# A change to a kernel

A Trainium2 kernel in raw Bass. Each change is traced through the code before it is run; then its result is given, and at the end why.

## The inputs

The reference program's inputs, by name, type and shape:

~~~text
x: float32 [10000, 768]
src: int32 [12500]
dst: int32 [12500]
L0_gnn_norm_g: float32 [768]
L0_gnn_norm_b: float32 [768]
L0_gnn_W1: float32 [768, 768]
L0_gnn_a_src1: float32 [4, 192]
L0_gnn_a_dst1: float32 [4, 192]
L0_gnn_b1: float32 [768]
L0_gnn_W2: float32 [768, 192]
L0_gnn_a_src2: float32 [2, 96]
L0_gnn_a_dst2: float32 [2, 96]
L0_gnn_b2: float32 [192]
L0_gnn_Wu: float32 [960, 768]
L0_gnn_bu: float32 [768]
L1_gnn_W_fc: float32 [64, 64]
L1_gnn_attn_l: float32 [12, 64]
L1_gnn_attn_r: float32 [12, 64]
L1_gnn_W_res: float32 [64, 64]
L2_gnn_W: float32 [768, 768]
L2_gnn_b: float32 [768]
L3_gnn_W1: float32 [768, 768]
L3_gnn_b1: float32 [768]
L3_gnn_W2: float32 [768, 768]
L3_gnn_b2: float32 [768]
~~~

## The kernel

This version passes the check below. Parts that the changes do not touch are left out, as marked.

~~~python
import concourse.bass as bass
from concourse import mybir
from concourse.alu_op_type import AluOpType as ALU
from contextlib import ExitStack
F32 = mybir.dt.float32
F32R = mybir.dt.float32r
BF16 = mybir.dt.bfloat16
I32 = mybir.dt.int32
ACT = mybir.ActivationFunctionType
AX = mybir.AxisListType
P = 128
N = 10000
E = 12500
D = 768
NT = (N + P - 1) // P
LAST_ROWS = N - (NT - 1) * P
GROUP = 4
NC = -(-E // (P * GROUP)) * GROUP
# ... lines 19 to 24 left out
EPS = 1e-5
SLOPE = 0.2
KC = D // P
# ... lines 28 to 30 left out
UNROLL = 4
# ... lines 32 to 34 left out
HB, HX, HC = 198, 196, 10
C1 = 4 * HB
# ... lines 37 to 40 left out
AT_A, AT_B = 98, 138
assert EP * EC == E and NT % UNROLL == 3
class Count:
# ... lines 44 to 49 left out
    def link(self, eng, ins):
        self.n += 1
        ins.then_inc(self.sem, 1)
        eng.wait_ge(self.sem, self.base + self.n)
# ... lines 54 to 92 left out
def tile_rows(ap, t):
    if isinstance(t, int):
        return ap[t * P:t * P + rows_of(t), :]
# ... lines 96 to 101 stand in the diff
    sc1 = dram("sc1", (N, 10))
    h2 = dram("h2", (N, HX))
    out2 = dram("out2", (N, 192))
    u = dram("u", (N, CU))
    x1 = dram("x1", (N, D + 25))
    sc3 = dram("sc3", (N, 25))
    packed2 = dram("packed2", ((NC + 2) * P, 2))
    sources = dram("sources", (NT * P, 1))
    x2 = dram("x2", (2 * N, D))
    x3 = dram("x3", (2 * N, D))
    with ExitStack() as ctx:
        def sb(name, shape, dt=F32):
            return ctx.enter_context(nc.sbuf_tensor(name, shape, dt))
        g = {
            "iota": sb("iota", [P, P]), "ident": sb("ident", [P, P]), "upper": sb("upper", [P, P]),
            "ones": sb("ones", [P, P]), "last_lane": sb("last_lane", [P, 1]), "eps": sb("eps", [P, 1]),
            "own": sb("own", [P, NT]), "dinv": sb("dinv", [P, NT]), "own1": sb("own1", [P, NT]),
            "has_own": sb("has_own", [P, NT]), "has_in": sb("has_in", [P, NT]),
# ... lines 120 to 123 left out
            "one_i": sb("one_i", [P, NT], I32), "sq": sb("sq", [P, NT]), "deg": sb("deg", [P, NT]), "deg_eps": sb("deg_eps", [P, NT]),
            "src2_i": sb("src2_i", [P, NC], I32), "put2_i": sb("put2_i", [P, NC], I32),
            "seg_end2": sb("seg_end2", [P, NC]), "carry_end2": sb("carry_end2", [P, NC]),
            "same_f": sb("same_f", [NC, H_MAX * P]), "same_b": sb("same_b", [NC, H_MAX * P]),
            "cont_f": sb("cont_f", [NC, P]), "cont_b": sb("cont_b", [NC, P]),
# ... lines 129 to 135 stand in the diff
                return mid.enter_context(nc.sbuf_tensor(name, shape, dt))
            g["rows_x"] = mid_sb("rows_x", [P, SC, D + 25])
            g["alpha"], g["own_w"] = mid_sb("alpha", [P, NC, H_MAX]), mid_sb("own_w", [P, NC, H_MAX])
            update_pass(nc, g, a, u, out2, x1, sc3)
            third_layer(nc, g, x1, sc3, agg)
        g["rows"] = sb("rows", [P, S2, D])
        heads_pass(nc, g, a, x1, agg, x2[0:N, :])
# ... lines 143 to 145 left out
        conv_layer(nc, g, "cv", x2, x3[0:N, :], a["L2_gnn_W"], a["L2_gnn_b"], res=x2)
        conv_layer(nc, g, "c3a", x3, x2[0:N, :], a["L3_gnn_W1"], a["L3_gnn_b1"])
        conv_layer(nc, g, "c3b", x2, out, a["L3_gnn_W2"], a["L3_gnn_b2"], res=x3, last=True)
# ... lines 149 to 151 left out
    def to(self, t):
        while self.t < t:
            self.step(self.t)
            self.t += 1
def rest_groups(eng, g, body):
    total = eng.value_load(g["total_i"][0:1, 0:1], min_val=0, max_val=E)
    with eng.If(total > SG * GROUP * P):
        with eng.Fori(0, (NG - SG) // 2) as k:
# ... lines 160 to 166 stand in the diff
        def overlay(name, *makers):
            made, most, base = [], 0, nc.sbuf_base
# ... lines 169 to 175 left out
        T = 2 * NT
        ins = sb("ins", [P, UNROLL, D])
        xn = sb("xn", [P, 2, D])
# ... lines 179 to 186 stand in the diff
        own_e = sb("own_e", [P, NC])
        own_r = sb("own_r", [NC, P])
        pen_rf, pen_rb = sb("pen_rf", [4, NC]), sb("pen_rb", [4, NC])
        cpen_f, cpen_b = sb("cpen_f", [NC, P]), sb("cpen_b", [NC, P])
        (w1_hi, w1_lo), (ring, kept_rows, stage) = overlay(
            "a",
            lambda s: (s("w1_hi", [P, KC, C1], F32R), s("w1_lo", [P, KC, C1], F32R)),
            lambda s: (lambda r: (r[:, 0:GROUP * 2 * C1].rearrange("p (c k f) -> p c k f", c=GROUP, k=2),
                                  r[:, 0:SC * 2 * HX].rearrange("p (c k f) -> p c k f", c=SC, k=2),
                                  s("stage", [P, GROUP, 2, HX])))(s("rows", [P, SC * 2 * HX])))
        (w1, w_st), hots_, (wu_hi, wu_lo) = overlay(
# ... lines 198 to 225 left out
        def prep_tiles(s):
            return {n: s(n, shape, dt) for n, shape, dt in (
                ("hi_f", [EP, EC], F32), ("lo_f", [EP, EC], F32), ("rec", [EP, EC, 2], F32),
                ("diff", [EP, EC], F32), ("same", [EP, EC], F32), ("rank", [EP, EC], F32),
                ("rank_i", [EP, EC], I32), ("ix4", [EP, GROUP], I32), ("rec4", [EP, GROUP, 2], F32),
# ... lines 231 to 237 stand in the diff
        pt.update(prep_tiles(sb))
        pt.update(early)
        pt.update(hots_)
        b_col, g_col, b1_col, c_col = sb("b_col", [P, KC]), sb("g_col", [P, KC]), sb("b1_col", [96, 8]), sb("c_col", [96, 8])
        c_row = const[0:1, 0:D]
        b2_col, w_fc, att_t = sb("b2_col", [P, 2]), sb("w_fc", [64, 64]), sb("att_t", [64, 2, 12])
        turned_ps = ctx.enter_context(nc.psum_tensor("fr_turned_ps", [P, 8, P], F32))
        prods = [ctx.enter_context(nc.psum_tensor(f"fr_prod{i}", [P, 2, 512], F32)) for i in range(2)]
        pa = ctx.enter_context(nc.psum_tensor("fr_pa", [P, 512], F32))
        pb = ctx.enter_context(nc.psum_tensor("fr_pb", [P, 512], F32))
        HALF1 = C1 // 2
        pieces = [(0, 0, HALF1), (1, HALF1, C1)]
        loaded = [sem(f"loaded{j}") for j in range(UNROLL)]
        stored = [sem(f"stored{j}") for j in range(UNROLL)]
        built, turned, hi_done, split_done = sem("built"), sem("turned"), sem("hi_done"), sem("split_done")
        multiplied, prod_read, out_ready = sem("multiplied"), sem("prod_read"), sem("out_ready")
        spread, rooted, shifted = sem("spread"), sem("rooted"), sem("shifted")
        dve_self = sem("dve_self")
        w1_in, w2_in, small_in, wu_in = [sem(f"w1_in{s}") for s in range(KC)], sem("w2_in"), sem("small_in"), sem("wu_in")
# ... lines 257 to 259 left out
        const_ps, const_read, w1_rounded, w1_ready = sem("const_ps"), sem("const_read"), sem("w1_rounded"), sem("w1_ready")
        up_zero, v_made, v_read, wu_made, wu_rounded, wu_ready = (sem("up_zero"), sem("v_made"), sem("v_read"), sem("wu_made"),
                                                                  sem("wu_rounded"), sem("wu_ready"))
# ... lines 263 to 265 left out
        packs, slots, hots, hist, deg_done, deg_root, node_done, sc_stored = (
            sem("packs"), sem("slots"), sem("hots"), sem("hist"), sem("deg_done"), sem("deg_root"), sem("node_done"), sem("sc_stored"))
        zeros, reloaded, rows_done, rows_up, lists_done = (sem("zeros"), sem("reloaded"), sem("rows_done"), sem("rows_up"),
                                                           sem("lists_done"))
        lists_up, own_done = sem("lists_up"), sem("own_done")
# ... lines 271 to 287 left out
                self.r_fetch, self.r_copied = sem(tag + "r_fetch"), sem(tag + "r_copied")
        la, lb = Layer("a_"), Layer("b_")
# ... lines 290 to 295 stand in the diff
        def _(sp):
            sp.dma_start(pt["s_i"][:, :], a["src"].rearrange("(p c) -> p c", p=EP)).then_inc(edges_in, 16)
            sp.dma_start(pt["d_i"][:, :], a["dst"].rearrange("(p c) -> p c", p=EP)).then_inc(edges_in, 16)
            sp.dma_start(w2x[:, :, 0:192], a["L0_gnn_W2"].rearrange("(q p) c -> p q c", p=96)).then_inc(w2_in, 16)
            for s in range(KC):
                sp.dma_start(w1[:, s, :], a["L0_gnn_W1"][s * P:(s + 1) * P, :]).then_inc(w1_in[s], 16)
            with nc.allow_non_contiguous_dma(reason="small transposed loads"):
                for k, name in enumerate(("L0_gnn_a_src1", "L0_gnn_a_dst1")):
                    for h in range(4):
                        sp.dma_start(w2x[:, 2 * h:2 * h + 2, 196 + k], a[name][h, :].rearrange("(q p) -> p q", p=96)).then_inc(att1_in, 16)
# ... lines 306 to 313 stand in the diff
                    sp.wait_ge(out_ready, 2 * t + 2)
                    sp.dma_start(tile_rows(h1, t), outs[0:n, slot, :]).then_inc(stored[slot], 16)
# ... lines 316 to 326 stand in the diff
                                 zrow[0:n, 0:HALF].unsqueeze(1).to_broadcast([n, 2, HALF])).then_inc(zeros, 16)
                if T + 4 - NT <= t < T + 4:
                    n = rows_of(t - (T + 4 - NT))
                    sp.dma_start(tile_rows(x3[N:2 * N, :], t - (T + 4 - NT)).rearrange("n (a f) -> n a f", a=2),
                                 zrow[0:n, 0:HALF].unsqueeze(1).to_broadcast([n, 2, HALF])).then_inc(zeros, 16)
                if 8 <= t < 8 + NT:
                    n = rows_of(t - 8)
                    sp.dma_start(tile_rows(agg, t - 8).rearrange("n (a f) -> n a f", a=2),
                                 zrow[0:n, :].unsqueeze(1).to_broadcast([n, 2, AGG_W // 2])).then_inc(zeros, 16)
                if 0 <= t - 4 < T:
# ... lines 337 to 341 left out
            def store_scores(t):
                sp.wait_ge(out_ready, 2 * t + 2)
                sp.wait_ge(node_done, 1)
                sp.dma_start(tile_rows(sc1, t), sc_o[0:rows_of(t), t, :]).then_inc(sc_stored, 16)
# ... lines 346 to 361 left out
            sp.dma_start(pt["sd_r"][:, :, :], packed[P:P + NC * P, :].rearrange("(c j) w -> c j w", j=P)).then_inc(reloaded, 16)
# ... lines 363 to 370 left out
            sp.dma_start(pt["one_r"][:, :], sources.rearrange("(t p) w -> t (p w)", p=P)).then_inc(named_in, 16)
            sp.dma_start(pt["sd_r"][:, :, :], packed2[P:P + NC * P, :].rearrange("(c j) w -> c j w", j=P)).then_inc(reloaded2, 16)
# ... lines 373 to 382 left out
        def _(pool):
            nc.gpsimd.memset(pt["pad"][:, :], float(FAR)).then_inc(pads, 1)
            nc.gpsimd.memset(g["ident"][:, :], 0.0).then_inc(consts, 1)
            nc.gpsimd.memset(g["ones"][:, :], 1.0).then_inc(consts, 1)
# ... lines 387 to 390 left out
            nc.gpsimd.memset(g["eps"][:, :], EPS).then_inc(consts, 1)
# ... lines 392 to 402 left out
            pool.dma_start(packed.rearrange("(p c) w -> p (c w)", p=P), pt["pad"][:, :]).then_inc(padded, 16)
            pool.dma_start(packed2.rearrange("(p c) w -> p (c w)", p=P), pt["pad"][:, :]).then_inc(padded2, 16)
            pool.dma_start(sources.rearrange("(p c) w -> p (c w)", p=P), pt["pad"][:, 0:NT]).then_inc(padded3, 16)
# ... lines 406 to 428 left out
            for c in range(SC):
                pool.wait_ge(turned, AT_R2 + 4 + c)
# ... lines 431 to 456 left out
            pool.wait_ge(own_done, 1)
            nc.gpsimd.memset(gt["from_src"][:, :, :], 0.0).then_inc(la.zeroed, 1)
            nc.gpsimd.memset(gt["from_dst"][:, :, :], 0.0).then_inc(la.zeroed, 1)
# ... lines 460 to 466 stand in the diff
                nc.gpsimd.tensor_copy(gt["ixr"][:, 0, :], g["src_i"][:, bass.ds(r * GROUP + SC, GROUP)]).then_inc(sm, 1)
                nc.gpsimd.tensor_copy(gt["ixr"][:, 1, :], g["dst_i"][:, bass.ds(r * GROUP + SC, GROUP)]).then_inc(sm, 1)
# ... lines 469 to 509 left out
            for c in range(SC + 2):
                if c < SC:
                    if c >= GROUP:
                        pool.wait_ge(la.ready, 3 * (c - GROUP) + 3)
                    rows_from(h1, ring[:, c % GROUP, 0, :], g["src_i"][:, c:c + 1], la.rows_in[c % GROUP])
                    rows_from(h1, ring[:, c % GROUP, 1, :], g["dst_i"][:, c:c + 1], la.rows_in[c % GROUP])
                if c >= 2:
                    put(la, c - 2, h2, HX)
            for j in range(GROUP):
                pool.wait_ge(la.put[j], 16 * SG)
            sum_rest(la, h1, ring, h2, HX)
            nc.gpsimd.memset(kept_rows[:, :, :, :], 0.0).then_inc(lb.zeroed, 1)
# ... lines 522 to 528 stand in the diff
            pool.wait_ge(lb.scores_in, 32 * SC)
            nc.gpsimd.memset(gt["scr"][:, 1:2], 0.0).then_inc(lb.fetched, 1)
            for c in range(SC):
                put(lb, c, out2, 192)
            for j in range(GROUP):
                pool.wait_ge(lb.put[j], 16 * SG)
            sum_rest(lb, h2, stage, out2, 192)
        @block.vector
        def _(dve):
            v, n = nc.vector, [0]
            def link(made):
                n[0] += 1
                made.then_inc(dve_self, 1)
                dve.wait_ge(dve_self, n[0])
# ... lines 543 to 567 left out
            def fold_low(s):
                dve.wait_ge(w1_rounded, s + 1)
                v.scalar_tensor_tensor(w1_lo[:, s, :], w_st[:, s, :], g_col[:, s:s + 1], w1_hi[:, s, :].bitcast(F32),
                                       ALU.mult, ALU.subtract).then_inc(w1_ready, 1)
            def fold_all():
# ... lines 573 to 575 left out
                for s in range(1, KC, 2):
                    dve.wait_ge(folded, s + 1)
                    v.tensor_copy(w_st[:, s, :].rearrange("p (a f) -> p a f", a=2), prods[s % 2][:, :, 0:HALF1]).then_inc(st_dve, 1)
                    fold_low(s - 1)
                    fold_low(s)
            def fold_const():
                dve.wait_ge(col_ps, 1)
                v.tensor_copy(c_col[:, :], pa[0:96, 400:408]).then_inc(col_read, 1)
                dve.wait_ge(const_ps, 1)
                link(v.tensor_copy(const[:, 0:HALF1], pa[:, 0:HALF1]))
                link(v.tensor_copy(const[:, HALF1:C1], pb[:, 0:HALF1]))
                v.memset(scrap[:, :], 0.0).then_inc(const_read, 1)
            def stat(t):
                s2, slot = t % 2, t % UNROLL
                dve.wait_ge(loaded[slot], 16 * (t // UNROLL + 1))
                if t >= 2:
# ... lines 592 to 609 stand in the diff
                if t >= UNROLL:
                    dve.wait_ge(stored[slot], stored_by(t - UNROLL))
                o = outs[:, slot, :]
                v.tensor_tensor(o.rearrange("p (a f) -> p a f", a=2), prods[t % 2][:, :, 0:HALF1],
                                const[:, :].rearrange("p (a f) -> p a f", a=2), ALU.add).then_inc(prod_read, 1)
                dve.wait_ge(prod_read, t + 1)
                heads = o.rearrange("p (h f) -> p h f", h=4)
                v.tensor_copy(sc_o[:, t, 0:8].rearrange("p (h k) -> p h k", h=4), heads[:, :, 196:198]).then_inc(out_ready, 1)
                v.tensor_reduce(h2_o[:, slot, :], o.rearrange("p (h f) -> p f h", h=4)[:, 0:HX, :], AX.X, ALU.add).then_inc(out_ready, 1)
            def step(t):
                if t + 1 < NT:
                    stat(t + 1)
# ... lines 622 to 628 stand in the diff
            fold_all()
            bg = Steps(step)
# ... lines 631 to 634 left out
            for i in range(EC // HC):
# ... lines 636 to 644 left out
                dve.wait_ge(hots, 3 * i + 2)
                v.tensor_tensor(hi4[:, :, 1, :], hi4[:, :, 0, :], pt["same"][:, cols].unsqueeze(2).to_broadcast([EP, HC, NT]),
# ... lines 647 to 664 stand in the diff
            v.tensor_copy(sc_o[:, :, 9], g["dinv"][:, :]).then_inc(node_done, 1)
            dve.wait_ge(node_done, 1)
# ... lines 667 to 713 left out
            link(v.tensor_scalar(pt["tmp_c"][:, :], pt["dst_c"][:, :], -float(FAR), None, ALU.add))
            link(v.tensor_tensor(pt["tmp_c"][:, :], pt["tmp_c"][:, :], g["last_c"][:, :], ALU.mult))
            link(v.tensor_scalar(pt["tmp_c"][:, :], pt["tmp_c"][:, :], float(FAR), None, ALU.add))
            v.tensor_copy(g["put_i"][:, :], pt["tmp_c"][:, :]).then_inc(lists_done, 1)
# ... lines 718 to 747 left out
            for r in range(3):
                bg.to(AT_V + 2 * r + 1)
                dve.wait_ge(v_made, r + 1)
                v.tensor_copy(vb[:, :, :].rearrange("p k c -> p (k c)")[:, 512 * r:512 * r + 512], pa[:, :]).then_inc(v_read, 1)
# ... lines 752 to 756 left out
                link(v.tensor_tensor(wu[:, s, s * P:(s + 1) * P], wu[:, s, s * P:(s + 1) * P], g["ident"][:, :], ALU.add))
# ... lines 758 to 772 left out
            for s in range(KC):
                bg.to(AT_LO + s + 1)
                dve.wait_ge(wu_rounded, s + 1)
                v.tensor_tensor(wu_lo[:, s, :], wu[:, s, :], wu_hi[:, s, :].bitcast(F32), ALU.subtract).then_inc(wu_ready, 1)
# ... lines 777 to 784 left out
            link(v.tensor_scalar(pt["tmp_c"][:, :], pb[:, 128:128 + NC], float(N - FAR), None, ALU.add))
# ... lines 786 to 806 left out
            link(v.tensor_tensor(pt["tmp_c"][:, :], pt["tmp_c"][:, :], pb[:, 400:400 + NC], ALU.mult))
            link(v.tensor_scalar(pt["tmp_c"][:, :], pt["tmp_c"][:, :], float(FAR), None, ALU.add))
# ... lines 809 to 844 left out
            def weigh(l, H, ssrc, sdst, osrc, at):
# ... lines 846 to 862 left out
                v.tensor_tensor(zor, zor, top, ALU.subtract).then_inc(l.topped, 1)
# ... lines 864 to 952 left out
        def _(act):
# ... lines 954 to 959 left out
            for s in range(KC):
                act.wait_ge(w1_turned, s + 1)
                nc.scalar.activation(w1t[:, :, s * P:(s + 1) * P], (turned_ps[:, :, :], prods[0][:, :, :].rearrange("p a (b c) -> p (a b) c", b=4))[s % 2][0:96],
                                     ACT.Copy).then_inc(w1t_act, 1)
            def fold_high(s):
                act.wait_ge(st_dve if s % 2 else st_act, s // 2 + 1)
                nc.scalar.activation(w1_hi[:, s, :], w_st[:, s, :], ACT.Copy, scale=g_col[:, s:s + 1]).then_inc(w1_rounded, 1)
            def fold_all():
                act.wait_ge(small_in, 48)
                for s in range(0, KC, 2):
                    act.wait_ge(folded, s + 1)
                    nc.scalar.activation(w_st[:, s, :].rearrange("p (a f) -> p a f", a=2), prods[s % 2][:, :, 0:HALF1],
                                         ACT.Copy).then_inc(st_act, 1)
                    if s:
                        fold_high(s - 1)
                    fold_high(s)
                fold_high(KC - 1)
# ... lines 977 to 983 stand in the diff
                act.wait_ge(shifted, t + 1)
                if t >= 2:
                    act.wait_ge(turned, t - 1)
                nc.scalar.activation(xn[:, s2, :], ins[:, t % UNROLL, :], ACT.Identity, bias=shift[:, s2, :],
                                     scale=rstd[:, s2, :]).then_inc(built, 1)
            def high(t):
# ... lines 990 to 1007 stand in the diff
            fold_all()
# ... lines 1009 to 1015 stand in the diff
                nc.scalar.activation(wu_hi[:, s, :], pt["wu"][:, s, :], ACT.Copy).then_inc(wu_rounded, 1)
            def exps(l, H, at):
# ... lines 1018 to 1022 left out
            def keep(l, c, wide):
# ... lines 1024 to 1026 left out
                nc.scalar.activation(gt["sums"][:, c % GROUP, 0:wide], (pa, pb)[c % 2][:, 0:wide], ACT.Copy).then_inc(l.kept, 1)
            def keep_rest(l, wide):
                def body(r):
                    for j in range(GROUP):
                        act.wait_ge(l.r_summed, r * GROUP + (j + 1))
                        nc.scalar.activation(gt["sums"][:, j, 0:wide], (pa, pb)[j % 2][:, 0:wide], ACT.Copy).then_inc(l.r_kept, 1)
# ... lines 1033 to 1047 left out
        def _(pe):
            ident = g["ident"]
# ... lines 1050 to 1052 left out
            nc.tensor.matmul(pb[0:EP, 0:1], pt["before"][0:EP, 0:EP], last_rank, start=True, stop=True)
            nc.tensor.matmul(pb[:, 1:2], g["ones"][0:EP, :], last_rank, start=True, stop=True).then_inc(offset, 1)
            for s in range(KC):
                pe.wait_ge(w1_in[s], 16)
# ... lines 1057 to 1081 left out
            def fold_const():
                pe.wait_ge(bias_read, 1)
                for q in range(8):
                    made = nc.tensor.transpose(pa[0:96, 400 + q:401 + q], c_row[:, 96 * q:96 * q + 96], ident[0:1, 0:1])
                made.then_inc(col_ps, 1)
                pe.wait_ge(col_read, 1)
                for h in range(4):
                    for q in (2 * h, 2 * h + 1):
                        made = nc.tensor.matmul((pa, pb)[h // 2][:, HB * (h % 2):HB * (h % 2) + HB], c_col[:, q:q + 1].to_broadcast([96, P]),
                                                w2x[:, q, :], start=(q == 2 * h), stop=(q == 2 * h + 1 and h > 0), skip_group_check=True)
                    if h == 0:
                        for q in range(8):
                            made = nc.tensor.matmul(pa[:, 0:HX], b1_col[:, q:q + 1].to_broadcast([96, P]), w2x[:, q, 0:HX],
# ... lines 1095 to 1114 stand in the diff
                    pe.wait_ge(w1_ready, KC)
                if t == NT:
                    pe.wait_ge(wu_ready, KC)
                for s in range(KC):
                    for i, (l, w) in enumerate(((hi, w_hi), (hi, w_lo), (lo, w_hi))):
                        for bank, c0, c1 in pieces:
                            made = nc.tensor.matmul(prods[s2][:, bank, 0:c1 - c0], l[:, s2, s, :], w[:, s, c0:c1],
# ... lines 1122 to 1128 stand in the diff
            bg = Steps(step)
            for s in range(KC):
                fold(s)
# ... lines 1132 to 1135 left out
            for i in range(EC // HC):
                bg.to(AT_HIST + 2 * i + 2)
                pe.wait_ge(hots, 3 * (i + 1))
                for c in range(HC):
                    made = nc.tensor.matmul(pa[:, 0:2 * NT], pt["lo_hot"][:, i % 2, c * P:(c + 1) * P],
# ... lines 1141 to 1158 left out
            nc.tensor.matmul(pb[0:NC, 0:1], pt["before"][0:NC, 0:NC], pt["tot2"][:, :], start=True, stop=True)
            nc.tensor.matmul(pb[:, 1:2], g["ones"][0:NC, :], pt["tot2"][:, :], start=True, stop=True).then_inc(offset2, 1)
# ... lines 1161 to 1177 left out
            for p in range(2):
                for c in range(2):
                    made = nc.tensor.matmul((pa, pb)[p][:, 0:HALF1], b2_col[:, c:c + 1].to_broadcast([P, P]),
                                            g["w_up"][:, c, p * HALF1:(p + 1) * HALF1], start=(c == 0), stop=(c == 1))
# ... lines 1182 to 1186 left out
            nc.tensor.transpose(pb[:, 256:256 + NT], pt["one_r"][:, :], ident[0:NT, 0:NT])
            nc.tensor.transpose(pb[:, 0:NC], pt["sd_r"][:, :, 0], idn)
            nc.tensor.transpose(pb[:, 128:128 + NC], pt["sd_r"][:, :, 1], idn).then_inc(lists_up2, 1)
            bg.to(AT_L2 + 2)
            pe.wait_ge(rows_done2, 1)
# ... lines 1192 to 1197 stand in the diff
                if l is la and k == 1:
                    nc.tensor.transpose(pb[0:NC, 384:384 + P], own_e[:, :], ident[:, :])
# ... lines 1200 to 1203 left out
                nc.tensor.transpose(pb[0:NC, 256:256 + H], gt["ze_f"][0:H, :], ident[0:H, 0:H])
                nc.tensor.transpose(pb[0:NC, 288:288 + H], gt["ze_b"][0:H, :], ident[0:H, 0:H]).then_inc(l.carries_up, 1)
# ... lines 1206 to 1256 left out
def update_pass(nc, g, a, u, out2, x1, sc3):
    with ExitStack() as ctx:
        def sb(name, shape, dt=F32):
            return ctx.enter_context(nc.sbuf_tensor("up_" + name, shape, dt))
# ... lines 1261 to 1266 left out
        stats, mv = sb("stats", [P, 2, 2, 6]), sb("mv", [P, 2, 2])
        root, rstd, shift = sb("root", [P, 2, 1]), sb("rstd", [P, 2, 1]), sb("shift", [P, 2, 1])
        turned_ps = ctx.enter_context(nc.psum_tensor("up_turned_ps", [P, 2, 512], F32))
# ... lines 1270 to 1276 left out
        padded, turned, copied, multiplied, prod_read = sem("padded"), sem("turned"), sem("copied"), sem("multiplied"), sem("prod_read")
        halved, spread, rooted, shifted, parted, scored, polished = (
            sem("halved"), sem("spread"), sem("rooted"), sem("shifted"), sem("parted"), sem("scored"), sem("polished"))
# ... lines 1280 to 1294 left out
        def _(sp):
            def step(t, slot, turn):
# ... lines 1297 to 1299 left out
                if at_least(t, UNROLL):
                    sp.wait_ge(turned, t - UNROLL + 1)
                sp.dma_start(o2[0:n, slot, 0:192], tile_rows(out2, t)).then_inc(o2_in[slot], 16)
                if at_least(t, UNROLL):
                    sp.wait_ge(prod_read, t - UNROLL + 1)
# ... lines 1305 to 1307 left out
        def _(dve):
            v = nc.vector
            def end(t, slot, turn):
                s2 = slot % 2
                dve.wait_ge(u_in[slot], turn * 16 + 16)
                dve.wait_ge(multiplied, t + 1)
                v.tensor_tensor(y[:, slot, :].rearrange("p (a f) -> p a f", a=2), prods[s2][:, :, 0:HALFC],
                                ut[:, slot, :].rearrange("p (a f) -> p a f", a=2), ALU.add).then_inc(prod_read, 1)
                dve.wait_ge(prod_read, t + 1)
                v.bn_stats(stats[:, s2, 0, :], y[:, slot, 0:HALF]).then_inc(halved, 1)
                v.bn_stats(stats[:, s2, 1, :], y[:, slot, HALF:D]).then_inc(halved, 1)
                dve.wait_ge(halved, t * 2 + 2)
                v.memset(scrap[:, :], 0.0)
                v.bn_aggr(mv[:, s2, :], stats[:, s2, :, :].rearrange("p a s -> p (a s)")).then_inc(spread, 1)
            def shift_of(t, slot, turn):
                s2 = slot % 2
                dve.wait_ge(rooted, t + 1)
                if at_least(t, 1):
                    dve.wait_ge(polished, t)
                v.reciprocal(rstd[:, s2, :], root[:, s2, :]).then_inc(shifted, 1)
                dve.wait_ge(shifted, t * 2 + 1)
# ... lines 1329 to 1346 left out
        def _(act):
# ... lines 1348 to 1356 left out
            def polish(t, slot, turn):
# ... lines 1358 to 1362 left out
                nc.scalar.activation(x_o[:, slot, 0:D], y[:, slot, 0:D], ACT.Identity, bias=shift[:, s2, :],
                                     scale=rstd[:, s2, :]).then_inc(polished, 1)
# ... lines 1365 to 1392 left out
                    made = nc.tensor.transpose(turned_ps[:, slot % 2, k * P:(k + 1) * P], o2[:, slot, k * P:(k + 1) * P], g["ident"][:, :])
# ... lines 1394 to 1411 left out
def third_layer(nc, g, x1, sc3, agg):
# ... lines 1413 to 1415 left out
    with ExitStack() as ctx:
        def sb(name, shape, dt=F32):
            return ctx.enter_context(nc.sbuf_tensor("l1_" + name, shape, dt))
# ... lines 1419 to 1436 left out
        pa = ctx.enter_context(nc.psum_tensor("l1_pa", [P, 512], F32))
        pb = ctx.enter_context(nc.psum_tensor("l1_pb", [P, 512], F32))
# ... lines 1439 to 1448 left out
        cleared, rows_in, dst_in, spread, repeated = (sem("cleared"), sem("rows_in"), sem("dst_in"), sem("spread"),
# ... lines 1450 to 1463 left out
        ident = g["ident"]
# ... lines 1465 to 1523 left out
            def link(made):
                n[0] += 1
                made.then_inc(dve_self, 1)
                dve.wait_ge(dve_self, n[0])
# ... lines 1528 to 1805 left out
def heads_pass(nc, g, a, x1, agg, x2):
    H, F = 12, D
    with ExitStack() as ctx:
        def sb(name, shape, dt=F32):
            return ctx.enter_context(nc.sbuf_tensor("hds_" + name, shape, dt))
# ... lines 1811 to 1814 left out
        hi = sb("hi", [P, 2, 2 * KC, P])
        x_o = sb("x_o", [P, UNROLL, D])
        w_st = sb("w_st", [P, 2, P])
        stats, mv = sb("stats", [P, 2, 2, 6]), sb("mv", [P, 2, 2])
        root, rstd, shift = sb("root", [P, 2, 1]), sb("rstd", [P, 2, 1]), sb("shift", [P, 2, 1])
        scrap, scrap_p = sb("scrap", [P, 1]), sb("scrap_p", [P, 1])
        turned_ps = ctx.enter_context(nc.psum_tensor("hds_turned_ps", [P, 2 * KC, P], F32))
        prods = [ctx.enter_context(nc.psum_tensor(f"hds_prod{i}", [P, 2, 512], F32)) for i in range(2)]
        loaded = [sem(f"loaded{j}") for j in range(UNROLL)]
        more_in = [sem(f"more_in{j}") for j in range(UNROLL)]
        stored = [sem(f"stored{j}") for j in range(UNROLL)]
        w_up, w_turned, cleared, indexed, owned, scaled, built = sem("w_up"), sem("w_turned"), sem("cleared"), sem("indexed"), sem("owned"), sem("scaled"), sem("built")
        turned, hi_done, multiplied, prod_read = sem("turned"), sem("hi_done"), sem("multiplied"), sem("prod_read")
        halved, spread, rooted, shifted, polished = sem("halved"), sem("spread"), sem("rooted"), sem("shifted"), sem("polished")
# ... lines 1829 to 1839 left out
        def _(pool):
# ... lines 1841 to 1848 left out
            def scale(t, slot, turn):
# ... lines 1850 to 1874 left out
                v.scalar_tensor_tensor(own_w[:, slot % 2, :], more[:, slot, F:F + H], g["has_in"][:, bass.ds(t, 1)],
                                       g["has_own"][:, bass.ds(t, 1)].to_broadcast([P, H]), ALU.mult, ALU.add).then_inc(owned, 1)
# ... lines 1877 to 1879 left out
                v.scalar_tensor_tensor(x[:, s2, :], more[:, slot, 0:F], g["has_in"][:, bass.ds(t, 1)], x[:, s2, :],
                                       ALU.mult, ALU.add).then_inc(built, 1)
# ... lines 1882 to 1916 left out
        def _(act):
# ... lines 1918 to 1922 left out
            def root_of(t, slot, turn):
                act.wait_ge(spread, t + 1)
                nc.scalar.activation(root[:, slot % 2, :], mv[:, slot % 2, 1:2], ACT.Sqrt, bias=g["deg_eps"][:, bass.ds(t, 1)],
                                     scale=g["deg"][:, bass.ds(t, 1)]).then_inc(rooted, 1)
            def polish(t, slot, turn):
# ... lines 1928 to 1931 left out
                nc.scalar.activation(x_o[:, slot, :], y[:, s2, :], ACT.Identity, bias=shift[:, s2, :],
                                     scale=rstd[:, s2, :]).then_inc(polished, 1)
# ... lines 1934 to 1964 left out
                    nc.tensor.transpose(turned_ps[:, KC + s, :], row[:, slot, s * P:(s + 1) * P], g["ident"][:, :])
                pe.wait_ge(built, t + 1)
                for s in range(KC):
                    made = nc.tensor.transpose(turned_ps[:, s, :], x[:, slot % 2, s * P:(s + 1) * P], g["ident"][:, :])
# ... lines 1969 to 1986 left out
def conv_layer(nc, g, tag, table, out, weights, bias, res=None, last=False):
    with ExitStack() as ctx:
        def sb(name, shape, dt=F32):
            return ctx.enter_context(nc.sbuf_tensor(f"{tag}_{name}", shape, dt))
# ... lines 1991 to 2003 left out
        hi, lo = sb("hi", [P, 2, KC, P], F32R), sb("lo", [P, 2, KC, P], F32R)
        outs = sb("outs", [P, UNROLL, D])
        scrap, scrap_p = sb("scrap", [P, 1]), sb("scrap_p", [P, 1])
        stats, mv = sb("stats", [P, 2, 2, 6]), sb("mv", [P, 2, 2])
        root, rstd, shift = sb("root", [P, 2, 1]), sb("rstd", [P, 2, 1]), sb("shift", [P, 2, 1])
        w_hi, w_lo, const = g["w_hi"], g["w_lo"], g["w_const"]
        turned_ps = ctx.enter_context(nc.psum_tensor(f"{tag}_turned_ps", [P, 8, P], F32))
        prods = [ctx.enter_context(nc.psum_tensor(f"{tag}_prod{i}", [P, 2, 512], F32)) for i in range(2)]
        loaded = [sem(f"loaded{j}") for j in range(UNROLL)]
        more_in = [sem(f"more_in{j}") for j in range(UNROLL)]
        stored = [sem(f"stored{j}") for j in range(UNROLL)]
        indexed, scaled, built = sem("indexed"), sem("scaled"), sem("built")
        turned, hi_done, split_done = sem("turned"), sem("hi_done"), sem("split_done")
        multiplied, prod_read, summed = sem("multiplied"), sem("prod_read"), sem("summed")
        halved, spread, rooted, shifted, polished = sem("halved"), sem("spread"), sem("rooted"), sem("shifted"), sem("polished")
# ... lines 2019 to 2105 left out
                v.scalar_tensor_tensor(x[:, s2, :], more[:, slot, :], g["has_in"][:, bass.ds(t, 1)], x[:, s2, :],
                                       ALU.mult, ALU.add).then_inc(built, 1)
# ... lines 2108 to 2125 left out
                v.scalar_tensor_tensor(ys, res_in[:, slot, :], g["sq"][:, bass.ds(t, 1)], ys, ALU.mult, ALU.add).then_inc(summed, 1)
# ... lines 2127 to 2151 left out
        def _(act):
# ... lines 2153 to 2169 left out
            def scale(t, slot, turn):
# ... lines 2171 to 2179 left out
            def root_of(t, slot, turn):
# ... lines 2181 to 2183 left out
                else:
                    nc.scalar.activation(root[:, slot % 2, :], mv[:, slot % 2, 1:2], ACT.Sqrt, bias=g["deg_eps"][:, bass.ds(t, 1)],
                                         scale=g["deg"][:, bass.ds(t, 1)]).then_inc(rooted, 1)
            def polish(t, slot, turn):
# ... lines 2188 to 2194 left out
                if norm:
                    nc.scalar.activation(outs[:, slot, :], y[:, s2, :], ACT.Identity, bias=shift[:, s2, :],
                                         scale=rstd[:, s2, :]).then_inc(polished, 1)
                else:
                    nc.scalar.activation(outs[:, slot, :], y[:, s2, :], ACT.Relu,
                                         scale=g["dinv"][:, bass.ds(t, 1)]).then_inc(polished, 1)
# ... lines 2201 to 2253 left out
                    made = nc.tensor.transpose(turned_ps[:, s, :], x[:, slot % 2, s * P:(s + 1) * P], g["ident"][:, :])
# ... lines 2255 to 2289 left out
~~~

## The check

Each version is built for the chip and then run in the instruction-level simulator with its race detector on. The run must end, and the outputs must be finite and agree with the reference within bounds. A version can fail by a data race, a semaphore race, a deadlock, NaN or inf, wrong values, a read of memory that it has not written, or a refusal by the build. The simulator fills memory that was never written with NaN and refuses most reads of bytes that still belong to an earlier tile.

## Change 1, to the kernel above

~~~diff
--- before.py
+++ after.py
@@ -96,6 +96,7 @@
     return ap[bass.ds(t * P, P), :]
 def build(nc, a, out):
     dram = lambda name, shape, dt=F32: nc.dram_tensor(name, shape, dt, kind="Internal").ap()
+    stash = dram("stash", (NT, 2, P, KC * P))
     packed = dram("packed", ((NC + 2) * P, 2))
     agg = dram("agg", (N, AGG_W))
     h1 = dram("h1", (N, C1))
@@ -129,7 +130,7 @@
             "row_f": sb("row_f", [H_MAX, NC]), "row_b": sb("row_b", [H_MAX, NC]),
             "w_up": sb("w_up", [P, 2, CU]), "v_sum": sb("v_sum", [P, 24]),
         }
-        first_layers(nc, g, a, packed, packed2, sources, agg, h1, sc1, h2, out2, u, x2, x3)
+        first_layers(nc, g, a, stash, packed, packed2, sources, agg, h1, sc1, h2, out2, u, x2, x3)
         g["more"], g["w_h"] = sb("more", [P, UNROLL, AGG_W]), sb("w_h", [P, 2, P])
         with ExitStack() as mid:
             def mid_sb(name, shape, dt=F32):
@@ -160,7 +161,7 @@
             for j in (0, 1):
                 with eng.If(total > k * (2 * GROUP * P) + (SG + j) * GROUP * P):
                     body(k * 2 + j)
-def first_layers(nc, g, a, packed, packed2, sources, agg, h1, sc1, h2, out2, u, x2, x3):
+def first_layers(nc, g, a, stash, packed, packed2, sources, agg, h1, sc1, h2, out2, u, x2, x3):
     with ExitStack() as ctx:
         def sb(name, shape, dt=F32):
             return ctx.enter_context(nc.sbuf_tensor("fr_" + name, shape, dt))
@@ -179,8 +180,8 @@
         hi, lo = sb("hi", [P, 2, KC, P], F32R), sb("lo", [P, 2, KC, P], F32R)
         outs = sb("outs", [P, UNROLL, C1])
         h2_o, sc_o = sb("h2_o", [P, UNROLL, HX]), sb("sc_o", [P, NT, 10])
-        stats, mv = sb("stats", [P, 2, 2, 6]), sb("mv", [P, 2, 2])
-        root, rstd, shift = sb("root", [P, 2, 1]), sb("rstd", [P, 2, 1]), sb("shift", [P, 2, 1])
+        stats, mv = sb("stats", [P, 2, 2, 6]), sb("mv", [P, NT, 2])
+        root, rstd, shift = sb("root", [P, NT, 1]), sb("rstd", [P, 2, 1]), sb("shift", [P, 2, 1])
         scrap = sb("scrap", [P, 1])
         const = sb("const", [P, C1])
         zrow = sb("zrow", [P, AGG_W // 2])
@@ -231,7 +232,7 @@
                 ("pad", [P, (NC + 2) * 2], F32),
                 ("dst_c", [P, NC], F32), ("sd_r", [NC, P, 2], F32), ("prv", [NC, 1], F32), ("nxt", [NC, 1], F32),
                 ("carry_r", [NC, 1], F32),
-                ("tmp_c", [P, NC], F32), ("deg", [P, NT], F32), ("node", [P, NT], F32), ("node_f", [P, NT], F32), ("one_r", [NT, P], F32),
+                ("tmp_c", [P, NC], F32), ("node", [P, NT], F32), ("node_f", [P, NT], F32), ("one_r", [NT, P], F32),
                 ("all_f", [NC, 1], F32), ("all_b", [NC, 1], F32),
                 ("before", [P, P], F32), ("scr_p", [P, 8], F32))}
         (w1t, w2x, att2, early), pt, gt = overlay("c", setup_tiles, late_tiles, graph_tiles)
@@ -290,6 +291,15 @@
         block = ctx.enter_context(nc.Block())
         def tile_of(t):
             return t if t < NT else t - NT
+        stashed = w1_in[0:2]
+        def stashed_by(t):
+            return 16 + 32 * (t // 2 + 1)
+        def again_by(t):
+            k = t - NT
+            return 16 * len(range(k % 2, NT, UNROLL)) + 32 * (k // 2 + 1)
+        def turned_again(t):
+            k = (t - NT) % 2
+            return ins[:, 2 * k, :], ins[:, 2 * k + 1, :]
         def stored_by(t):
             return sum(48 if s < NT else 16 for s in range(t % UNROLL, t + 1, UNROLL))
         @block.sync
@@ -306,8 +316,21 @@
             def load(t):
                 slot, n = t % UNROLL, rows_of(tile_of(t))
                 if t >= UNROLL:
-                    sp.wait_ge(built if t - UNROLL < NT else turned, t - UNROLL + 1)
+                    sp.wait_ge(built, t - UNROLL + 1)
                 sp.dma_start(ins[0:n, slot, :], tile_rows(a["x"], tile_of(t))).then_inc(loaded[slot], 16)
+            def stash_turned(t):
+                sp.wait_ge(split_done, t + 1)
+                for i, half in enumerate((hi, lo)):
+                    sp.dma_start(stash[t, i], half[:, t % 2, :, :].bitcast(F32).rearrange("p s n -> p (s n)")).then_inc(stashed[t % 2], 16)
+            def load_turned(t):
+                k = t - NT
+                sp.wait_ge(stashed[k % 2], stashed_by(k))
+                if k < 2:
+                    sp.wait_ge(built, NT)
+                else:
+                    sp.wait_ge(hi_done, NT + 2 * (k - 1))
+                for i, half in enumerate(turned_again(t)):
+                    sp.dma_start(half, stash[k, i]).then_inc(loaded[k % 2], 16)
             def store(t):
                 slot, n = t % UNROLL, rows_of(tile_of(t))
                 if t < NT:
@@ -316,11 +339,15 @@
                     sp.dma_start(tile_rows(h2, t), h2_o[0:n, slot, :]).then_inc(stored[slot], 16)
                     sp.dma_start(tile_rows(out2, t), h2_o[0:n, slot, 0:192]).then_inc(stored[slot], 16)
                 else:
-                    sp.wait_ge(prod_read, t + 1)
+                    sp.wait_ge(out_ready, t + NT + 1)
                     sp.dma_start(tile_rows(u, t - NT), outs[0:n, slot, :]).then_inc(stored[slot], 16)
             def step(t):
-                if t < T:
+                if 0 <= t - 3 < NT:
+                    stash_turned(t - 3)
+                if t < NT:
                     load(t)
+                elif t < T:
+                    load_turned(t)
                 if 8 <= t < 8 + NT:
                     n = rows_of(t - 8)
                     sp.dma_start(tile_rows(x2[N:2 * N, :], t - 8).rearrange("n (a f) -> n a f", a=2),
@@ -460,7 +487,7 @@
             nc.gpsimd.memset(ring[:, :, :, :], 0.0).then_inc(la.zeroed, 1)
             pool.wait_ge(la.zeroed, 3)
             for c in range(SC):
-                pool.wait_ge(turned, NT + 5 + 2 * c // 3)
+                pool.wait_ge(multiplied, NT + 3 + 2 * c // 3)
                 rows_from(sc1, gt["from_src"][:, c, :], g["src_i"][:, c:c + 1], la.scores_in)
                 rows_from(sc1, gt["from_dst"][:, c, :], g["dst_i"][:, c:c + 1], la.scores_in)
             def index_rest(r, sm, base):
@@ -522,7 +549,7 @@
             nc.gpsimd.memset(stage[:, :, :, :], 0.0).then_inc(lb.zeroed, 1)
             pool.wait_ge(lb.zeroed, 2)
             for c in range(SC):
-                pool.wait_ge(turned, AT_B - 10 + c // 2)
+                pool.wait_ge(multiplied, AT_B - 12 + c // 2)
                 rows_from(h2, kept_rows[:, c, 0, :], g["src_i"][:, c:c + 1], lb.scores_in)
                 rows_from(h2, kept_rows[:, c, 1, :], g["dst_i"][:, c:c + 1], lb.scores_in)
             fetch_rest(lb, h2, stage, 192, 4)
@@ -592,18 +619,26 @@
                     dve.wait_ge(built, t - 1)
                 v.bn_stats(stats[:, s2, 0, :], ins[:, slot, 0:HALF])
                 link(v.bn_stats(stats[:, s2, 1, :], ins[:, slot, HALF:D]))
-                v.bn_aggr(mv[:, s2, :], stats[:, s2, :, :].rearrange("p a s -> p (a s)")).then_inc(spread, 1)
+                v.bn_aggr(mv[:, t, :], stats[:, s2, :, :].rearrange("p a s -> p (a s)")).then_inc(spread, 1)
             def shift_of(t):
                 s2 = t % 2
                 dve.wait_ge(rooted, t + 1)
-                link(v.reciprocal(rstd[:, s2, :], root[:, s2, :]))
-                v.scalar_tensor_tensor(shift[:, s2, :], mv[:, s2, 0:1], -1.0, rstd[:, s2, :], ALU.mult, ALU.mult).then_inc(shifted, 1)
+                link(v.reciprocal(rstd[:, s2, :], root[:, t, :]))
+                v.scalar_tensor_tensor(shift[:, s2, :], mv[:, t, 0:1], -1.0, rstd[:, s2, :], ALU.mult, ALU.mult).then_inc(shifted, 1)
             def low(t):
                 dve.wait_ge(hi_done, t + 1)
                 if t >= 2:
                     dve.wait_ge(multiplied, t - 1)
                 s2 = t % 2
                 v.tensor_tensor(lo[:, s2, :, :], turned_ps[:, 0:KC, :], hi[:, s2, :, :].bitcast(F32), ALU.subtract).then_inc(split_done, 1)
+            def end_again(t):
+                slot = t % UNROLL
+                if t == NT:
+                    dve.wait_ge(const_ps, 2)
+                    link(v.tensor_copy(const[:, 0:HALF1], pa[:, 0:HALF1]))
+                    link(v.tensor_copy(const[:, HALF1:C1], pb[:, 0:HALF1]))
+                dve.wait_ge(prod_read, t + 1)
+                v.scalar_tensor_tensor(outs[:, slot, :], const[:, :], mv[:, t - NT, 0:1], outs[:, slot, :], ALU.mult, ALU.add).then_inc(out_ready, 1)
             def end(t):
                 slot = t % UNROLL
                 dve.wait_ge(multiplied, t + 1)
@@ -622,7 +657,9 @@
                     shift_of(t + 1)
                 if 0 <= t - 2 < NT:
                     end(t - 2)
-                if t < T:
+                if NT <= t - 2 < T:
+                    end_again(t - 2)
+                if t < NT:
                     low(t)
             stat(0)
             shift_of(0)
@@ -647,18 +684,17 @@
                                 ALU.mult).then_inc(hots, 1)
             bg.to(AT_NODE)
             dve.wait_ge(hist, EC // HC)
-            v.tensor_scalar(pt["deg"][:, :], pa[:, 0:NT], 1.0, None, ALU.add).then_inc(deg_done, 1)
+            v.tensor_scalar(g["deg"][:, :], pa[:, 0:NT], 1.0, None, ALU.add).then_inc(deg_done, 1)
             link(v.tensor_copy(g["own"][:, :], pa[:, NT:2 * NT]))
             link(v.tensor_scalar(g["own1"][:, :], g["own"][:, :], 1.0, None, ALU.add))
             link(v.tensor_scalar(g["has_own"][:, :], g["own"][:, :], 1.0, None, ALU.min))
-            link(v.tensor_tensor(g["has_in"][:, :], pt["deg"][:, :], g["own1"][:, :], ALU.subtract))
+            link(v.tensor_tensor(g["has_in"][:, :], g["deg"][:, :], g["own1"][:, :], ALU.subtract))
             link(v.tensor_scalar(g["has_in"][:, :], g["has_in"][:, :], 1.0, None, ALU.min))
             link(v.tensor_scalar(pt["node_f"][:, :], g["has_in"][:, :], -float(FAR), float(FAR), ALU.mult, ALU.add))
             link(v.tensor_tensor(pt["node_f"][:, :], pt["node_f"][:, :], pt["node"][:, :], ALU.add))
             link(v.tensor_copy(g["in_i"][:, :], pt["node_f"][:, :]))
             bg.to(AT_NODE + 1)
-            link(v.tensor_copy(g["deg"][:, :], pt["deg"][:, :]))
-            link(v.tensor_scalar(g["deg_eps"][:, :], pt["deg"][:, :], EPS, None, ALU.mult))
+            link(v.tensor_scalar(g["deg_eps"][:, :], g["deg"][:, :], EPS, None, ALU.mult))
             dve.wait_ge(deg_root, 1)
             link(v.reciprocal(g["dinv"][:, :], g["sq"][:, :]))
             link(v.tensor_copy(sc_o[:, :, 8], g["own"][:, :]))
@@ -977,7 +1013,7 @@
             def root_of(t):
                 s2 = t % 2
                 act.wait_ge(spread, t + 1)
-                nc.scalar.activation(root[:, s2, :], mv[:, s2, 1:2], ACT.Sqrt, bias=g["eps"][:, 0:1]).then_inc(rooted, 1)
+                nc.scalar.activation(root[:, t, :], mv[:, t, 1:2], ACT.Sqrt, bias=g["eps"][:, 0:1]).then_inc(rooted, 1)
             def normalise(t):
                 s2 = t % 2
                 root_of(t)
@@ -990,18 +1026,31 @@
                 act.wait_ge(turned, t + 1)
                 if t >= 2:
                     act.wait_ge(multiplied, t - 1)
+                    act.wait_ge(stashed[t % 2], stashed_by(t - 2))
                 nc.scalar.activation(hi[:, t % 2, :, :], turned_ps[:, 0:KC, :], ACT.Copy).then_inc(hi_done, 1)
+            def halves_again(t):
+                k = t - NT
+                act.wait_ge(loaded[k % 2], again_by(t))
+                act.wait_ge(multiplied, t - 1)
+                if k < 2:
+                    act.wait_ge(stashed[t % 2], stashed_by(t - 2))
+                for half, src in zip((hi, lo), turned_again(t)):
+                    nc.scalar.activation(half[:, t % 2, :, :].rearrange("p s n -> p (s n)"), src, ACT.Copy).then_inc(hi_done, 1)
             def copy_out(t):
                 slot = t % UNROLL
                 act.wait_ge(multiplied, t + 1)
+                if t == NT:
+                    act.wait_ge(out_ready, 2 * NT)
                 act.wait_ge(stored[slot], stored_by(t - UNROLL))
                 nc.scalar.activation(outs[:, slot, :].rearrange("p (a f) -> p a f", a=2), prods[t % 2][:, :, 0:HALF1],
-                                     ACT.Copy).then_inc(prod_read, 1)
+                                     ACT.Copy, scale=root[:, t - NT, :]).then_inc(prod_read, 1)
             def step(t):
                 if t + 1 < NT:
                     normalise(t + 1)
-                if t < T:
+                if t < NT:
                     high(t)
+                elif t < T:
+                    halves_again(t)
                 if NT <= t - 2 < T:
                     copy_out(t - 2)
             normalise(0)
@@ -1009,7 +1058,7 @@
             bg = Steps(step)
             bg.to(AT_NODE + 1)
             act.wait_ge(deg_done, 1)
-            nc.scalar.activation(g["sq"][:, :], pt["deg"][:, :], ACT.Sqrt).then_inc(deg_root, 1)
+            nc.scalar.activation(g["sq"][:, :], g["deg"][:, :], ACT.Sqrt).then_inc(deg_root, 1)
             for s in range(KC):
                 bg.to(AT_LO + s)
                 act.wait_ge(wu_made, 1)
@@ -1095,20 +1144,19 @@
                                                     start=False, stop=(q == 7), skip_group_check=True)
                 made.then_inc(const_ps, 1)
             def turn_over(t):
-                if t < NT:
-                    pe.wait_ge(built, t + 1)
-                else:
-                    pe.wait_ge(loaded[t % UNROLL], 16 * (t // UNROLL + 1))
+                pe.wait_ge(built, t + 1)
                 if t >= 1:
                     pe.wait_ge(split_done, t)
                 for s in range(KC):
-                    src = xn[:, t % 2, s * P:(s + 1) * P] if t < NT else ins[:, t % UNROLL, s * P:(s + 1) * P]
-                    made = nc.tensor.transpose(turned_ps[:, s, :], src, ident[:, :])
+                    made = nc.tensor.transpose(turned_ps[:, s, :], xn[:, t % 2, s * P:(s + 1) * P], ident[:, :])
                 made.then_inc(turned, 1)
             def multiply(t):
                 s2 = t % 2
                 w_hi, w_lo = (w1_hi, w1_lo) if t < NT else (wu_hi, wu_lo)
-                pe.wait_ge(split_done, t + 1)
+                if t < NT:
+                    pe.wait_ge(split_done, t + 1)
+                else:
+                    pe.wait_ge(hi_done, NT + 2 * (t - NT + 1))
                 if t >= 2:
                     pe.wait_ge(prod_read, t - 1)
                 if t == 0:
@@ -1122,7 +1170,7 @@
                                                     start=(s == 0 and i == 0), stop=(s == KC - 1 and i == 2))
                 made.then_inc(multiplied, 1)
             def step(t):
-                if t < T:
+                if t < NT:
                     turn_over(t)
                 if 0 <= t - 1 < T:
                     multiply(t - 1)
@@ -1192,6 +1240,15 @@
             nc.tensor.matmul(pb[:, 200:200 + NC], pt["carry_r"][:, :].to_broadcast([NC, P]), idn, start=True, stop=True)
             nc.tensor.transpose(pb[:, 300:300 + NC], pt["end_r"][:, :], idn)
             nc.tensor.transpose(pb[:, 400:400 + NC], pt["is_last"][:, :], idn).then_inc(rows_up2, 1)
+            bg.to(NT + 1)
+            pe.wait_ge(own_done, 1)
+            pe.wait_ge(wu_ready, KC)
+            for p in range(2):
+                for s in range(KC):
+                    for i, w in enumerate((wu_hi, wu_lo)):
+                        made = nc.tensor.matmul((pa, pb)[p][:, 0:HALF1], g["ones"][:, :].bitcast(F32R), w[:, s, p * HALF1:(p + 1) * HALF1],
+                                                start=(s == 0 and i == 0), stop=(s == KC - 1 and i == 1))
+            made.then_inc(const_ps, 1)
             def hop(l, k, H, at):
                 bg.to(at + 1)
                 pe.wait_ge(l.edges, k)
~~~

### Trace

1. The hunks, in the diff's order.
   - DRAM `stash` (79, 2, 128, 768) is added and passed down.
   - `mv` grows to [P, 79, 2] and `root` to [P, 79, 1]; `pt["deg"]` goes.
   - Helpers are added: `stashed = w1_in[0:2]`, `stashed_by`, `again_by`, `turned_again`.
   - SP: `stash_turned`, `load_turned`, a new `store` wait on `out_ready`, a new `step`.
   - Pool: two waits move from `turned` to `multiplied`.
   - DVE: per-tile `mv`/`root`; `end_again`; `low` only for t < 79; `deg` goes straight into `g["deg"]`.
   - ACT: `high` waits for the stash; `halves_again`; `copy_out` scales by `root`.
   - PE: no transposes after tile 78; `multiply` waits on `hi_done`; column sums of `wu` go into `pa`/`pb`.

2. Algebra. `rstd` is the reciprocal of `root`, and `shift` is -mean·rstd, so xn = (x - mean)/root and x = root·xn + mean. Then x·wu = root·(xn·wu) + mean·colsum(wu). `copy_out` gives the first term with `scale=root[:, t - NT, :]`. `end_again` adds `const` times `mv[:, t - NT, 0:1]`. A matmul with `ones` as stationary puts the column sum on every partition, and hi plus lo are both accumulated. The values agree.

3. `stashed` on reused semaphores. w1_in[0] and w1_in[1] each hold 16 from the weight load. Tile 0 adds 32, giving 48 = 16+32·1; tile 2 gives 80; tile 78 gives 16+32·40 = 1296. Can a stash increment satisfy `pe.wait_ge(w1_in[s], 16)`? The first stash waits `split_done` 1, which needs turn_over(0); that is issued after `bg = Steps(step)`, below the fold's definition, and `multiply` needs the folded weights. The folds are called before the printed `bg.to` lines. The printed order closes it.
   Can the DMAs of t and t+2 be in flight together on one semaphore? stash(t+2) waits split_done t+3, which follows hi(t+2), which waited `stashed_by(t)`. No. Only the pair of one tile shares it, and the wait asks for both.

4. Overwriting hi/lo while the stash reads. `high(t)` waits `stashed[t % 2], stashed_by(t - 2)`. `low(t)` writes lo after `hi_done` t+1, so it inherits that order. For t=79, `halves_again` waits stashed[1] for tile 77; for t=80, stashed[0] for tile 78. It also waits multiplied t-1: at 79 that is 78, the product of tile 77, which used buffer 1 = 79 % 2. From k=2 no stash uses the buffers. Closed.

5. `ins` reuse. k=0 takes slots 0 and 1, k=1 slots 2 and 3. Both wait `built` 79, after the last normalise; bn_stats precede that through `spread` and `shifted`. k=2 waits hi_done 79+2·1 = 81, which is both copies of k=0. k=78 waits 79+154 = 233, the copies of k=76. The `loaded` base is 16·len(range(0,79,4)) = 320, also 320 for slot 1; k=0 needs 352, k=2 384. The next pair is issued only after ACT consumed the previous pair, so no early completions of a later pair fill the count. The Trainium skill's DMA page warns of that sharing; it does not arise here.

6. `hi_done` and `prod_read` counts. `multiply(79)` waits 81, and `multiply(157)` waits 79+158 = 237 = 79+2·79. `prod_read` reaches 79 through DVE `end`, then ACT adds. Could ACT's increment arrive before DVE's for tile 78? `copy_out(79)` waits `out_ready` 158, incremented after `end(78)` passed its own prod_read wait. Ordered. `store(79)` waits out_ready 159 = 158+1, and `store(157)` 237. These agree.

7. Deadlock on SP. Step t first needs split_done(t-3). That needs loads through t-2, already issued, and hi(t-3) needs the stash of t-5, issued at step t-2. At step 79: stash 76, then load_turned(79) needing built 79 from ACT's step 77, whose earlier high(76) needs stash 74 from SP step 77. At step 80: stash 77, which ACT step 79 wants. At step 81: stash 78, then the load for k=2, which wants hi_done 81 from ACT step 79. The chain is acyclic.

8. PE column sums. `bg.to(NT + 1)` runs steps through 79, so multiply(78) is done. PE then waits `own_done` and `wu_ready`. DVE must give own_done before `end_again(79)`, which is in its step 81 and waits `const_ps` 2. The line giving own_done and its step are left out; AT_L2 is not printed. multiply(79) already needed wu_ready. Nothing printed makes a cycle. const_ps is 1 after `fold_const` and 2 after this, so the target is met once.

9. `pa`/`pb` occupancy. The sums overwrite pb, which DVE read for the list rows. Pool memsets `gt`, which overlays `pt`, straight after `own_done`, consistent with those reads being over by then. After the sums, the first printed writers are in `hop`, behind `bg.to(at + 1)` and `l.edges`. With AT_A = 98 the DVE has step 81 far behind it, though the increment of `edges` is left out. 396 columns fit one bank, and each chain starts with `start` at s=0, i=0.

10. `const` reuse. DVE's `end(78)` reads it, then waits prod_read 79 on its own instruction, before `end_again(79)` rewrites it with linked copies. `outs` is updated in place after prod_read t+1 and stored after out_ready. `copy_out` waits the store of t-4. Closed.

11. `turned` now stops at 79. The two waits above it were moved: `multiplied` reaches 158, and 82 + … and 126 + c//2 lie under that for plausible SC. One wait remains: `pool.wait_ge(turned, AT_R2 + 4 + c)`. Would it pass 79? AT_R2 and SC are left out. It precedes the own_done wait, and the list stage it serves precedes PE's `bg.to(NT + 1)`, so a value below 79 is likely but not shown.

12. `deg`. `g["deg"]` is written by the op that gave pt["deg"]; ACT's Sqrt waits deg_done, and two linked ops stand before `has_in` reads it. Later layers read the same name. Closed.

13. Space and legality. `mv` and `root` add 616+308 = 924 bytes per partition; the total cannot be formed. The stash operands are [128, 768] on both sides. ACT's copies write F32R tiles. The odd operand is `g["ones"][:, :].bitcast(F32R)`: a tile written as F32 by a Pool memset, beside w in F32R. 1.0 survives any rounding. The rest of the code rounds every visible F32R operand by an engine write, even recopying the reloaded halves, which hints at a builder rule. The Trainium skill does not state one, so this stays a risk, not a finding.

14. Weighing. Counts, buffers and algebra all close in the printed lines. The residual risks are the F32 `ones` viewed as F32R (refusal), the unseen AT_R2 wait and the unseen own_done step (hang). The riskiest new access is the overwrite of hi/lo under the stash DMAs, closed by `act.wait_ge(stashed[t % 2], stashed_by(t - 2))`. The forecast is a pass.

Verdict before the run: it passes the check (chance of passing: 60 in 100).

### Result

The version passed the check.

## Why change 1 passed

A near version failed with a semaphore race:

~~~text
SemaphoreRace: Activation (I-7290) increments semaphore 113:fr_prod_read from 79 to 80 and is not ordered after DVE (I-5308)'s wait for it >= 79, which can be met by DVE (I-5306) (incremented it to 79) and also by this update: on hardware the wait may pass after either.
~~~

From that version to this one:

~~~diff
--- before.py
+++ after.py
@@ -1040,4 +1040,6 @@
                 slot = t % UNROLL
                 act.wait_ge(multiplied, t + 1)
+                if t == NT:
+                    act.wait_ge(out_ready, 2 * NT)
                 act.wait_ge(stored[slot], stored_by(t - UNROLL))
                 nc.scalar.activation(outs[:, slot, :].rearrange("p (a f) -> p a f", a=2), prods[t % 2][:, :, 0:HALF1],
~~~

The likeliest place to break was the handover of `prod_read` from one engine to another. For tiles 0 to 78 only DVE's `end` increments it, and `end(78)` then waits on its own add with `dve.wait_ge(prod_read, t + 1)`, a target of 79. From tile 79 on, ACT's `copy_out` increments it.

The near version lacked the `if t == NT:` wait on `out_ready`. `copy_out(79)` waited for `multiplied` 80 and for `stored[3]` at tile 75. Of `prod_read`, `multiply(79)` needs only 78, and the message shows that none of its other waits follows DVE's add or its wait in `end(78)` either. ACT's increment from 79 to 80 could therefore also meet DVE's wait for 79, which is what the message says of I-7290, I-5306 and I-5308. The rule that decides: an increment that a `wait_ge` does not count, but could also be met by, must be ordered after the wait or after the increments that the wait counts.

Here `act.wait_ge(out_ready, 2 * NT)` asks for 158. Each of 79 `end` calls gives two increments, and both of the last call's come after its `prod_read` wait. ACT's first increment is thus ordered behind that wait, and ACT's queue keeps the later ones behind it. On a chip the near version could likely have let DVE read `outs` before the add landed; not run.

The trace in hindsight. Step 6 decided it: it asked whether ACT's increment could come before DVE's for tile 78 and closed it with `out_ready` 158, the very line the near version lacks. One count is false. Step 12 says "two linked ops stand before `has_in` reads it"; there are three, writing `own`, `own1` and `has_own`. The conclusion is unchanged.

Steps 8, 9 and 11 rested on left-out lines: where `own_done` and `edges` are incremented, and AT_R2 with SC. The pass settles, for this check, that those waits are met and that the F32 `ones` viewed as F32R is accepted; it settles nothing about the chip.

To carry over. When a change makes a second engine take over incrementing a semaphore, check that its first increment is ordered after the old engine's last wait on it or after the increments which that wait counts, not only that the totals agree.
